# A change to a kernel

A Trainium2 kernel in raw Bass. Each change is traced through the code before it is run; then its result is given, and at the end why.

## The inputs

From the reference program:

~~~python
kernel_name = 'mk_cond_resid_d2_seqx_r4_5b225a'
~~~

The reference program's inputs, by name, type and shape:

~~~text
x: float32 [2, 1024, 256]
cond_1024: float32 [2, 256]
L0_cond_base_layer: float32 [256, 256]
L0_cond_w1: float32 [256, 256]
L0_cond_b1: float32 [256]
L0_cond_w2: float32 [256, 4096]
L0_cond_b2: float32 [4096]
L0_cond_ln_g: float32 [256]
L0_cond_ln_b: float32 [256]
L1_cond_Wx: float32 [256, 256]
L1_cond_Wh: float32 [256, 256]
L1_cond_b: float32 [256]
~~~

## The kernel

This version passes the check below.

~~~python
from contextlib import ExitStack
import numpy as np
import concourse.bass as bass
from concourse import mybir
F32, F16 = mybir.dt.float32, mybir.dt.float16
ACT, ALU = mybir.ActivationFunctionType, mybir.AluOpType
P = 128
NB = 2
T = 1024
D = 256
NM = D // P
RANK = 8
COLS = NM * NB
BLOCK = 32
HALF = BLOCK // 2
NBLOCK = T // BLOCK
SCALE = 256.0
LN_EPS = 1e-5
A, B = 0, 1
def cond_recurrence(nc, x, cond, base, w1, b1, w2, b2, ln_g, ln_b, wx, wh, b, out):
    ctx = ExitStack()
    with ctx:
        def sb(name, shape, dt=F32):
            return ctx.enter_context(nc.sbuf_tensor(name, shape, dt))
        def pb(name, shape, dt=F32):
            return ctx.enter_context(nc.psum_tensor(name, shape, dt))
        def sem(name):
            return ctx.enter_context(nc.semaphore(name))
        ident = sb("ident", [P, P])
        ident16 = sb("ident16", [P, P], F16)
        wh_f = sb("wh_f", [P, NM, D])
        wx_f = sb("wx_f", [P, NM, D])
        base_f = sb("base_f", [P, NM, D])
        w1_f = sb("w1_f", [P, NM, D])
        w2_f = sb("w2_f", [P, NM, 2 * D * RANK])
        wh_s = sb("wh_s", [P, 2, NM, D], F16)
        wx_s = sb("wx_s", [P, 2, NM, D], F16)
        lay_f = sb("lay_f", [P, NB, NM, D])
        lay_s = sb("lay_s", [P, 2, NB, NM, D], F16)
        b_row = sb("b_row", [1, D])
        b_rest = sb("b_rest", [1, D])
        b_parts = sb("b_parts", [1, 3, D], F16)
        b_w = sb("b_w", [P, D], F16)
        ones = sb("ones", [P, HALF * NB], F16)
        cond_r = sb("cond_r", [NB, D])
        cond_n = sb("cond_n", [NB, D])
        cond_c = sb("cond_c", [P, COLS])
        stats = sb("stats", [NB, 6])
        mv = sb("mv", [NB, 2])
        veps = sb("veps", [NB, 1])
        rstd = sb("rstd", [NB, 2])
        warm = sb("warm", [NB, 1])
        vec_r = sb("vec_r", [3 * NM, P])
        vec_c = sb("vec_c", [P, 3, NM])
        ae = sb("ae", [P, NM, NB])
        hid = sb("hid", [P, NM, NB])
        hid_s = sb("hid_s", [P, NM, 2, NB], F16)
        w2_s = sb("w2_s", [P, 2, NM, 2 * D * RANK], F16)
        ab_sum = sb("ab_sum", [P, 4, RANK, NB])
        b2_c = sb("b2_c", [P, 4, RANK])
        ab_f = sb("ab_f", [P, 4, NB, RANK])
        ab_st = sb("ab_st", [P, 4, NB, 4, RANK], F16)
        ab_t = sb("ab_t", [NB * 4 * RANK, 4, P], F16)
        x_in = sb("x_in", [P, P])
        x_f = sb("x_f", [P, BLOCK, NM, NB])
        x_s = sb("x_s", [P, 2, NM, NB, BLOCK], F16)
        y_new = sb("y_new", [P, BLOCK, NM, NB])
        y_cur = sb("y_cur", [P, BLOCK, NM, NB])
        y_s = sb("y_s", [P, 2, BLOCK, NM, NB], F16)
        h_f = sb("h_f", [P, BLOCK, COLS])
        h_pre = sb("h_pre", [P, 2, NM, NB], F16)
        h_rnd = sb("h_rnd", [P, 2, NM, NB], F16)
        h_lo = sb("h_lo", [P, 2, NM, NB], F16)
        o_sum = sb("o_sum", [P, HALF * COLS])
        o_row = sb("o_row", [HALF * COLS, P])
        acc = [pb(f"acc{par}", [P, 512]) for par in range(2)]
        pre = [pb(f"pre{half}", [P, NM, 512]) for half in range(2)]
        p_w = pb("p_w", [P, 512])
        p_f = pb("p_f", [P, 512])
        s_cond, s_vec, s_w1, s_b2, s_base = sem("s_cond"), sem("s_vec"), sem("s_w1"), sem("s_b2"), sem("s_base")
        s_w2 = [sem(f"s_w2_{n}") for n in range(4 * NM)]
        s_wh, s_wx, s_b, s_bw = sem("s_wh"), sem("s_wx"), sem("s_b"), sem("s_bw")
        s_ident = sem("s_ident")
        s_ones = sem("s_ones")
        s_hi = sem("s_hi")
        s_split = sem("s_split")
        s_bparts = sem("s_bparts")
        s_var = sem("s_var")
        s_sqrt = sem("s_sqrt")
        s_norm = sem("s_norm")
        s_turn0 = sem("s_turn0")
        s_condc = sem("s_condc")
        s_vecc = sem("s_vecc")
        s_ae = sem("s_ae")
        s_hmm = sem("s_hmm")
        s_hid = sem("s_hid")
        s_hidhi = sem("s_hidhi")
        s_w2hi = sem("s_w2hi")
        s_w2lo = sem("s_w2lo")
        s_abcol = sem("s_abcol")
        s_abst = sem("s_abst")
        s_abt = sem("s_abt")
        s_abts = sem("s_abts")
        s_lmm = sem("s_lmm")
        s_lay = sem("s_lay")
        s_layhi = sem("s_layhi")
        s_layer = sem("s_layer")
        s_link = sem("s_link")
        s_sum = [sem("s_sumA"), sem("s_sumB")]
        s_presum = [sem("s_presumA"), sem("s_presumB")]
        s_hpre = [sem("s_hpreA"), sem("s_hpreB")]
        s_hrnd = [sem("s_hrndA"), sem("s_hrndB")]
        s_hf = [sem("s_hfA"), sem("s_hfB")]
        s_hlo = [sem("s_hloA"), sem("s_hloB")]
        s_hkeep = [sem("s_hkeepA"), sem("s_hkeepB")]
        s_fill = sem("s_fill")
        s_seed = [sem("s_seed0"), sem("s_seed1")]
        s_xload = sem("s_xload")
        s_xfree = sem("s_xfree")
        s_xturn = sem("s_xturn")
        s_xsplit = sem("s_xsplit")
        s_ymm = sem("s_ymm")
        s_ysplit = sem("s_ysplit")
        s_osum = sem("s_osum")
        s_oturn = sem("s_oturn")
        s_orow = sem("s_orow")
        s_store = sem("s_store")
        s_ofree = sem("s_ofree")
        s_own = sem("s_own")
        W2_PIECES = [(q, k) for q in range(4) for k in range(NM)]
        def tile_of_ab(q):
            return slice(q * P * RANK, (q + 1) * P * RANK)
        x_rows = x.rearrange("b t (m p) -> t m b p", p=P)
        out_rows = out.rearrange("b t (m p) -> t m b p", p=P)
        cols = lambda ap: ap.rearrange("p t m b -> p (t m b)")
        by_step = lambda ap: ap.rearrange("p m b t -> p t m b")
        def take(eng, s, n):
            eng.wait_ge(s, n)
            eng.sem_clear(s)
        PARTS = [(0, 0), (1, 0), (0, 1), (1, 1)]
        LAYER = [(bb, mo, ki, pw, px) for bb in range(NB) for mo in range(NM) for ki in range(NM) for pw, px in PARTS]
        PRODUCTS = [(mo, None, 0, 0) for mo in range(NM)] + [(mo, ki, pw, py) for mo in range(NM) for ki in range(NM)
                                                             for pw, py in PARTS]
        INPUT = sorted(PRODUCTS, key=lambda product: product[0])
        TILES = [(mo, ki) for mo in range(NM) for ki in range(NM)]
        FILL, LAYERS, SEED = 2, 8, 10
        def z_cols(half, u):
            at = (half * (HALF // 2) + u // 2) * COLS
            return slice(at, at + COLS)
        block = ctx.enter_context(nc.Block())
        @block.sync
        def _(sync):
            sync.dma_start(cond_r[:, :], cond).then_inc(s_cond, 16)
            for n, v in enumerate((ln_g, ln_b, b1)):
                sync.dma_start(vec_r[n * NM:(n + 1) * NM, :], v.rearrange("(m p) -> m p", p=P)).then_inc(s_vec, 16)
            sync.dma_start(w1_f[:, :, :], w1.rearrange("(k p) n -> p k n", p=P)).then_inc(s_w1, 16)
            for n, (q, k) in enumerate(W2_PIECES):
                sync.dma_start(w2_f[:, k, tile_of_ab(q)], w2[k * P:(k + 1) * P, tile_of_ab(q)]).then_inc(s_w2[n], 16)
            sync.dma_start(base_f[:, :, :], base.rearrange("(k p) n -> p k n", p=P)).then_inc(s_base, 16)
            sync.dma_start(x_in[:, :], x_rows[0:BLOCK]).then_inc(s_xload, 16)
            sync.dma_start(wh_f[:, :, :], wh.rearrange("(k p) n -> p k n", p=P)).then_inc(s_wh, 16)
            sync.dma_start(wx_f[:, :, :], wx.rearrange("(k p) n -> p k n", p=P)).then_inc(s_wx, 16)
            sync.wait_ge(s_xfree, 1)
            sync.dma_start(x_in[:, :], x_rows[BLOCK:2 * BLOCK]).then_inc(s_xload, 16)
            sync.sem_inc(s_ofree, 1)
            def store(q, t0, more=True):
                sync.wait_ge(s_orow, q + 1)
                sync.dma_start(out_rows[t0], o_row[:, :]).then_inc(s_store, 16)
                sync.wait_ge(s_store, (q + 1) * 16)
                if more:
                    sync.sem_inc(s_ofree, 1)
            with sync.Fori(0, NBLOCK - 2) as i:
                sync.wait_ge(s_xfree, i + 2)
                sync.dma_start(x_in[:, :], x_rows[bass.ds((i + 2) * BLOCK, BLOCK)]).then_inc(s_xload, 16)
                for half in range(2):
                    store(i * 2 + half, bass.ds(i * BLOCK + half * HALF, HALF))
            for q in range(2 * (NBLOCK - 2), 2 * NBLOCK):
                store(q, slice(q * HALF, (q + 1) * HALF), more=q < 2 * NBLOCK - 1)
        @block.gpsimd
        def _(pool):
            nc.gpsimd.memset(ident[:, :], 0.0).then_inc(s_ident, 1)
            nc.gpsimd.memset(ident16[:, :], 0.0).then_inc(s_ident, 1)
            nc.gpsimd.memset(ones[:, :], 1.0).then_inc(s_ones, 1)
            nc.gpsimd.memset(b_w[:, :], 0.0).then_inc(s_ones, 1)
            pool.wait_ge(s_ident, 2)
            for e in (ident, ident16):
                nc.gpsimd.affine_select(out=e[:, :], in_=e[:, :], compare_op=ALU.not_equal, fill=1.0,
                                        base=0, pattern=[[-1, P]], channel_multiplier=1).then_inc(s_ident, 1)
            pool.dma_start(b_row[:, :], b.rearrange("(a n) -> a n", a=1)).then_inc(s_b, 16)
            pool.dma_start(b2_c[:, :, :], b2.rearrange("(q p r) -> p q r", q=4, r=RANK)).then_inc(s_b2, 16)
            def step(n, ins):
                ins.then_inc(s_bparts, 1)
                pool.wait_ge(s_bparts, n)
            pool.wait_ge(s_b, 16)
            step(1, nc.gpsimd.tensor_scalar(b_row[:, :], b_row[:, :], SCALE, None, ALU.mult))
            step(2, nc.gpsimd.tensor_copy(b_parts[:, 0, :], b_row[:, :]))
            step(3, nc.gpsimd.tensor_sub(b_rest[:, :], b_row[:, :], b_parts[:, 0, :]))
            step(4, nc.gpsimd.tensor_copy(b_parts[:, 1, :], b_rest[:, :]))
            step(5, nc.gpsimd.tensor_sub(b_parts[:, 2, :], b_rest[:, :], b_parts[:, 1, :]))
            pool.wait_ge(s_ones, 2)
            pool.dma_start(b_w[0:3, :], b_parts[0:1, :, :]).then_inc(s_bw, 16)
        @block.tensor
        def _(pe):
            def turn_x():
                take(pe, s_xload, 16)
                nc.tensor.transpose(p_w[:, 0:P], x_in[:, :], ident[:, :]).then_inc(s_xturn, 1)
            def turn_out():
                take(pe, s_osum, 1)
                nc.tensor.transpose(p_w[0:HALF * COLS, 0:P], o_sum[:, :], ident[:, :]).then_inc(s_oturn, 1)
            def layer_products(todo):
                py = p_w[:, P:2 * P].rearrange("p (m b t) -> p m b t", m=NM, b=NB)
                for bb, mo, ki, pw, px in todo:
                    last = nc.tensor.matmul(py[:, mo, bb, :], lay_s[:, pw, bb, ki, mo * P:(mo + 1) * P],
                                            x_s[:, px, ki, bb, :], start=(bb, mo, ki, pw, px) == LAYER[0],
                                            stop=True, skip_group_check=True)
                return last
            def input_products(half, todo):
                t = slice(half * HALF, (half + 1) * HALF)
                for mo, ki, pw, py in todo:
                    dst = pre[half][:, mo, 0:HALF * NB]
                    out_channels = slice(mo * P, (mo + 1) * P)
                    if ki is None:
                        last = nc.tensor.matmul(dst, b_w[:, out_channels], ones[:, :], start=True, stop=True,
                                                skip_group_check=True)
                    else:
                        last = nc.tensor.matmul(dst, wx_s[:, pw, ki, out_channels], y_s[:, py, t, ki, :],
                                                start=False, stop=True, skip_group_check=True)
                return last
            def share(todo, n, k):
                return todo[k * n:(k + 1) * n]
            def clear_states(half):
                pe.sem_clear(s_hpre[half])
                pe.sem_clear(s_hrnd[half])
            def chain_step(half, u, last=False):
                par = u % 2
                full = acc[par][:, z_cols(half, u)].rearrange("p (m b) -> p m b", b=NB)
                def onto(dst, pw, mo, ki, h):
                    return nc.tensor.matmul(dst, wh_s[:, pw, ki, mo * P:(mo + 1) * P], h[:, par, ki, :],
                                            start=False, stop=True, skip_group_check=True)
                for ki in range(NM):
                    pe.wait_ge(s_hpre[half], NM * u + ki + 1)
                    for mo in range(NM):
                        for pw in range(2):
                            onto(full[:, mo, :], pw, mo, ki, h_pre)
                if not last:
                    pe.wait_ge(s_hrnd[half], u + 1)
                    for mo in range(NM):
                        for ki in range(NM):
                            done = onto(pre[half][:, mo, u * NB:(u + 1) * NB], 0, mo, ki, h_rnd)
                        done.then_inc(s_presum[half], 1)
                pe.wait_ge(s_hlo[half], u + 1)
                for mo, ki in TILES:
                    done = onto(full[:, mo, :], 0, mo, ki, h_lo)
                done.then_inc(s_sum[half], 1)
            def half_steps(half, first=False, last=False):
                for u in range(HALF):
                    if u >= SEED and u < SEED + 2 and not (last and half == B):
                        take(pe, s_seed[u % 2], 1)
                    chain_step(half, u, last=last and half == B and u == HALF - 1)
                    if u == 1 and not first:
                        turn_out()
                    if FILL <= u < FILL + 3 and not (last and half == B):
                        if u == FILL and half == B:
                            take(pe, s_ysplit, 1)
                        filled = input_products(1 - half, share(INPUT, 6, u - FILL))
                        if u == FILL + 2:
                            filled.then_inc(s_fill, 1)
                    if u == 6 and not first:
                        clear_states(1 - half)
                    if u == 7 and not first:
                        pe.sem_clear(s_hlo[1 - half])
                    if half == A and not last:
                        if u == 5:
                            turn_x()
                        if u == LAYERS:
                            take(pe, s_xsplit, 1)
                        if LAYERS <= u < LAYERS + 5:
                            product = layer_products(share(LAYER, 7, u - LAYERS))
                        if u == LAYERS + 4:
                            product.then_inc(s_ymm, 1)
            pe.wait_ge(s_ident, 4)
            pe.wait_ge(s_cond, 16)
            for k in range(NM):
                nc.tensor.transpose(p_w[:, k * NB:(k + 1) * NB], cond_r[:, k * P:(k + 1) * P], ident[0:NB, 0:NB])
            pe.wait_ge(s_vec, 48)
            nc.tensor.transpose(p_w[:, 64:64 + 3 * NM], vec_r[:, :], ident[0:3 * NM, 0:3 * NM]).then_inc(s_turn0, 1)
            pe.wait_ge(s_norm, 1)
            for k in range(NM):
                last = nc.tensor.transpose(pre[B][:, 0, k * NB:(k + 1) * NB], cond_n[:, k * P:(k + 1) * P],
                                           ident[0:NB, 0:NB])
            last.then_inc(s_turn0, 1)
            pe.wait_ge(s_ae, 1)
            pe.wait_ge(s_w1, 16)
            for mo in range(NM):
                for k in range(NM):
                    last = nc.tensor.matmul(p_w[:, 256 + mo * NB:256 + (mo + 1) * NB], w1_f[:, k, mo * P:(mo + 1) * P],
                                            ae[:, k, :], start=k == 0, stop=k == NM - 1)
            last.then_inc(s_hmm, 1)
            pe.wait_ge(s_hid, 1)
            for n, (q, k) in enumerate(W2_PIECES):
                if n == 6:
                    turn_x()
                for pw, ready in ((0, s_w2hi), (1, s_w2lo)):
                    pe.wait_ge(ready, n + 1)
                    for r in range(RANK):
                        c = 64 + (q * RANK + r) * 2 * NB
                        w = w2_s[:, pw, k, tile_of_ab(q)].rearrange("p (d r) -> p r d", r=RANK)
                        last = nc.tensor.matmul(pre[B][:, 0, c:c + 2 * NB], w[:, r, :],
                                                hid_s[:, k].rearrange("p s b -> p (s b)"),
                                                start=n == 0 and pw == 0 and r == 0, stop=True, skip_group_check=True)
            last.then_inc(s_abcol, 1)
            pe.wait_ge(s_abst, 1)
            for q in range(4):
                last = nc.tensor.matmul(pre[A][0:NB * 4 * RANK, 0, q * P:(q + 1) * P],
                                        ab_st[:, q].rearrange("p b s r -> p (b s r)"), ident16[:, :],
                                        start=q == 0, stop=True, skip_group_check=True)
            last.then_inc(s_abt, 1)
            pe.wait_ge(s_abts, 1)
            for bb in range(NB):
                rows = slice(bb * 4 * RANK, (bb + 1) * 4 * RANK)
                for k in range(NM):
                    last = nc.tensor.matmul(acc[bb][:, k * D:(k + 1) * D], ab_t[rows, k, :],
                                            ab_t[rows, 2:4, :].rearrange("p k d -> p (k d)"), start=k == 0, stop=True,
                                            skip_group_check=True)
                last.then_inc(s_lmm, 1)
            take(pe, s_xsplit, 1)
            for bb in range(NB):
                pe.wait_ge(s_layer, bb + 1)
                product = layer_products([p for p in LAYER if p[0] == bb])
            product.then_inc(s_ymm, 1)
            take(pe, s_ysplit, 1)
            pe.wait_ge(s_split, 2)
            pe.wait_ge(s_bw, 16)
            pe.wait_ge(s_ones, 2)
            input_products(A, INPUT).then_inc(s_fill, 1)
            for par in range(2):
                take(pe, s_seed[par], 1)
            half_steps(A, first=True)
            for _ in range(NBLOCK - 2):
                half_steps(B)
                half_steps(A)
            half_steps(B)
            half_steps(A, last=True)
            half_steps(B, last=True)
            turn_out()
        @block.scalar
        def _(act):
            def give_pre(n, m, src, func, scale):
                nc.scalar.activation(h_pre[:, n % 2, m, :], src, func, scale=scale).then_inc(s_hpre[(n // HALF) % 2], 1)
            def give_h(n, src, func, scale, rounded=True, final=False):
                half = (n // HALF) % 2
                if not final:
                    nc.scalar.activation(p_f[:, 0:COLS], src, func, scale=scale).then_inc(s_hf[half], 1)
                if rounded:
                    nc.scalar.activation(h_rnd[:, n % 2].rearrange("p m b -> p (m b)"), src, func,
                                         scale=scale).then_inc(s_hrnd[half], 1)
                nc.scalar.activation(h_f[:, (n - 1) % BLOCK, :], src, func, scale=scale).then_inc(s_hkeep[half], 1)
            def half_block(half, first=False, last=False):
                for u in range(HALF):
                    final = last and u == HALF - 1
                    n = half * HALF + u + 1
                    if not final:
                        for m in range(NM):
                            act.wait_ge(s_presum[half], NM * u + m + 1)
                            give_pre(n, m, pre[half][:, m, u * NB:(u + 1) * NB], ACT.Tanh, 1.0 / SCALE)
                    act.wait_ge(s_sum[half], u + 1)
                    give_h(n, acc[u % 2][:, z_cols(half, u)], ACT.Tanh, 1.0 / SCALE,
                           rounded=not (last and u >= HALF - 2), final=final)
                    if u == 1 and not first:
                        act.sem_clear(s_presum[1 - half])
                        act.sem_clear(s_sum[1 - half])
            act.wait_ge(s_var, 1)
            nc.scalar.activation(rstd[:, 1:2], veps[:, :], ACT.Sqrt).then_inc(s_sqrt, 1)
            nc.scalar.activation(warm[:, :], veps[:, :], ACT.Gelu)
            act.wait_ge(s_hmm, 1)
            act.wait_ge(s_vecc, 1)
            for m in range(NM):
                for dst in (hid_s[:, m, 0, :], hid[:, m, :]):
                    last = nc.scalar.activation(dst, p_w[:, 256 + m * NB:256 + (m + 1) * NB], ACT.Gelu, bias=vec_c[:, 2, m:m + 1])
            last.then_inc(s_hidhi, 1)
            def high(dst, src, s):
                act.wait_ge(s, 16)
                nc.scalar.activation(dst[:, 0].rearrange("p k n -> p (k n)"),
                                     src[:, :, :].rearrange("p k n -> p (k n)"), ACT.Copy,
                                     scale=SCALE).then_inc(s_hi, 1)
            for n, (q, k) in enumerate(W2_PIECES):
                act.wait_ge(s_w2[n], 16)
                nc.scalar.copy(w2_s[:, 0, k, tile_of_ab(q)], w2_f[:, k, tile_of_ab(q)]).then_inc(s_w2hi, 1)
            high(wh_s, wh_f, s_wh)
            high(wx_s, wx_f, s_wx)
            for bb in range(NB):
                act.wait_ge(s_lay, bb + 1)
                nc.scalar.copy(lay_s[:, 0, bb].rearrange("p k n -> p (k n)"),
                               lay_f[:, bb].rearrange("p k n -> p (k n)")).then_inc(s_layhi, 1)
            act.wait_ge(s_condc, 1)
            for m in range(NM):
                give_pre(0, m, cond_c[:, m * NB:(m + 1) * NB], ACT.Copy, 1.0)
            give_h(0, cond_c[:, :], ACT.Copy, 1.0)
            half_block(A, first=True)
            for _ in range(NBLOCK - 2):
                half_block(B)
                half_block(A)
            half_block(B)
            half_block(A)
            half_block(B, last=True)
        @block.vector
        def _(dve):
            px = p_w[:, 0:P].rearrange("p (t m b) -> p t m b", m=NM, b=NB)
            def split_x_high():
                take(dve, s_xturn, 1)
                nc.vector.tensor_copy(cols(x_f[:, :, :, :]), p_w[:, 0:P]).then_inc(s_xfree, 1)
                nc.vector.tensor_copy(by_step(x_s[:, 0]), px).then_inc(s_own, 1)
            def split_x_low():
                dve.wait_ge(s_own, 1)
                nc.vector.tensor_sub(by_step(x_s[:, 1]), px, by_step(x_s[:, 0])).then_inc(s_xsplit, 1)
            def finish_y():
                take(dve, s_ymm, 1)
                py = p_w[:, P:2 * P].rearrange("p (m b t) -> p t m b", m=NM, b=NB)
                nc.vector.scalar_tensor_tensor(y_new[:, :, :, :], x_f[:, :, :, :], 2.0, py,
                                               ALU.mult, ALU.add).then_inc(s_own, 1)
            def split_y_high():
                dve.wait_ge(s_own, 2)
                nc.vector.tensor_copy(cols(y_s[:, 0]), cols(y_new[:, :, :, :])).then_inc(s_own, 1)
            def split_y_low():
                take(dve, s_own, 3)
                nc.vector.tensor_sub(cols(y_s[:, 1]), cols(y_new[:, :, :, :]), cols(y_s[:, 0])).then_inc(s_ysplit, 1)
            def keep_y():
                nc.vector.tensor_copy(cols(y_cur[:, :, :, :]), cols(y_new[:, :, :, :])).then_inc(s_own, 1)
                take(dve, s_own, 1)
            def sum_out(half):
                steps = slice(half * HALF, (half + 1) * HALF)
                nc.vector.tensor_add(o_sum[:, :], cols(y_cur[:, steps]),
                                     h_f[:, steps, :].rearrange("p t c -> p (t c)")).then_inc(s_osum, 1)
            def row_out():
                take(dve, s_oturn, 1)
                take(dve, s_ofree, 1)
                nc.vector.tensor_copy(o_row[:, :], p_w[0:HALF * COLS, 0:P]).then_inc(s_orow, 1)
            def seed(half, par):
                early = pre[half][:, :, 0:HALF * NB].rearrange("p m (t q b) -> p t q m b", q=2, b=NB)[:, :, par]
                at = half * (HALF // 2) * COLS
                full = acc[par][:, at:at + (HALF // 2) * COLS].rearrange("p (t m b) -> p t m b", m=NM, b=NB)
                nc.vector.tensor_copy(full, early).then_inc(s_seed[par], 1)
            def chain_step(half, u):
                par = u % 2
                dve.wait_ge(s_hf[half], u + 1)
                nc.vector.tensor_sub(h_lo[:, par].rearrange("p m b -> p (m b)"), p_f[:, 0:COLS],
                                     h_pre[:, par].rearrange("p m b -> p (m b)")).then_inc(s_hlo[half], 1)
            def half_steps(half, first=False, last=False):
                for u in range(HALF):
                    chain_step(half, u)
                    if not first:
                        if u == 0:
                            dve.wait_ge(s_hkeep[half], 1)
                            sum_out(1 - half)
                        if u == 1:
                            dve.sem_clear(s_hf[1 - half])
                            dve.sem_clear(s_hkeep[1 - half])
                        if u == 2 and half == A:
                            keep_y()
                        if u == 3:
                            row_out()
                    if SEED - 1 <= u < SEED + 1 and not (last and half == B):
                        if u == SEED - 1:
                            take(dve, s_fill, 1)
                        dve.wait_ge(s_hkeep[half], u + 1)
                        seed(1 - half, (u - 1) % 2)
                    if half == B or last:
                        continue
                    if u == 6:
                        split_x_high()
                    if u == 7:
                        split_x_low()
                    if u == LAYERS + 5:
                        finish_y()
                    if u == LAYERS + 6:
                        split_y_high()
                    if u == LAYERS + 7:
                        split_y_low()
            count = [0]
            def linked(ins):
                count[0] += 1
                ins.then_inc(s_link, 1)
                dve.wait_ge(s_link, count[0])
            dve.wait_ge(s_cond, 16)
            linked(nc.vector.bn_stats(stats[:, :], cond_r[:, :]))
            linked(nc.vector.bn_aggr(mv[:, :], stats[:, :]))
            linked(nc.vector.tensor_scalar(veps[:, :], mv[:, 1:2], LN_EPS, None, ALU.add))
            dve.sem_inc(s_var, 1)
            dve.wait_ge(s_sqrt, 1)
            linked(nc.vector.reciprocal(rstd[:, 0:1], rstd[:, 1:2]))
            linked(nc.vector.tensor_scalar(rstd[:, 1:2], rstd[:, 0:1], rstd[:, 0:1], veps[:, 0:1], ALU.mult, ALU.mult))
            linked(nc.vector.tensor_scalar(rstd[:, 1:2], rstd[:, 1:2], -0.5, 1.5, ALU.mult, ALU.add))
            linked(nc.vector.tensor_mul(rstd[:, 0:1], rstd[:, 0:1], rstd[:, 1:2]))
            nc.vector.tensor_scalar(cond_n[:, :], cond_r[:, :], mv[:, 0:1], rstd[:, 0:1],
                                    ALU.subtract, ALU.mult).then_inc(s_norm, 1)
            dve.wait_ge(s_turn0, 1)
            nc.vector.tensor_copy(cond_c[:, :], p_w[:, 0:COLS]).then_inc(s_condc, 1)
            nc.vector.tensor_copy(vec_c[:, :, :].rearrange("p v m -> p (v m)"),
                                  p_w[:, 64:64 + 3 * NM]).then_inc(s_vecc, 1)
            dve.wait_ge(s_vecc, 1)
            dve.wait_ge(s_turn0, 2)
            for k in range(NM):
                last = nc.vector.tensor_scalar(ae[:, k, :], pre[B][:, 0, k * NB:(k + 1) * NB], vec_c[:, 0, k:k + 1],
                                               vec_c[:, 1, k:k + 1], ALU.mult, ALU.add)
            last.then_inc(s_ae, 1)
            dve.wait_ge(s_hidhi, 1)
            nc.vector.tensor_sub(hid_s[:, :, 1, :], hid[:, :, :], hid_s[:, :, 0, :]).then_inc(s_hid, 1)
            def low(dst, src, n):
                dve.wait_ge(s_hi, n + 1)
                nc.vector.scalar_tensor_tensor(
                    dst[:, 1].rearrange("p k n -> p (k n)"), src[:, :, :].rearrange("p k n -> p (k n)"), SCALE,
                    dst[:, 0].rearrange("p k n -> p (k n)"), ALU.mult, ALU.subtract).then_inc(s_split, 1)
            for n, (q, k) in enumerate(W2_PIECES):
                dve.wait_ge(s_w2hi, n + 1)
                nc.vector.tensor_sub(w2_s[:, 1, k, tile_of_ab(q)], w2_f[:, k, tile_of_ab(q)],
                                     w2_s[:, 0, k, tile_of_ab(q)]).then_inc(s_w2lo, 1)
            split_x_high()
            split_x_low()
            dve.wait_ge(s_b2, 16)
            dve.wait_ge(s_abcol, 1)
            pab = pre[B][:, 0, 64:64 + 4 * RANK * 2 * NB].rearrange("p (c s b) -> p s c b", s=2, b=NB)
            linked(nc.vector.tensor_add(ab_sum[:, :, :, :].rearrange("p q r b -> p (q r) b"), pab[:, 1],
                                        b2_c[:, :, :].rearrange("p q r -> p (q r)").unsqueeze(2)
                                        .broadcast_to([P, 4 * RANK, NB])))
            for bb in range(NB):
                last = nc.vector.tensor_add(ab_f[:, :, bb, :], ab_sum[:, :, :, bb],
                                            pab[:, 0, :, bb].rearrange("p (q r) -> p q r", r=RANK))
            linked(last)
            for ab, (hi, lo) in enumerate(((slice(0, 2), slice(2, 4)), (slice(0, 4, 2), slice(1, 4, 2)))):
                q = slice(2 * ab, 2 * ab + 2)
                st = ab_st[:, q].rearrange("p q b s r -> p (q b) s r")
                full = ab_f[:, q].rearrange("p q b r -> p (q b) r").unsqueeze(2).broadcast_to([P, 2 * NB, 2, RANK])
                linked(nc.vector.tensor_copy(st[:, :, hi, :], full))
                last = nc.vector.tensor_sub(st[:, :, lo, :], full, st[:, :, hi, :])
            last.then_inc(s_abst, 1)
            low(wh_s, wh_f, 0)
            dve.wait_ge(s_abt, 1)
            nc.vector.tensor_copy(ab_t[:, :, :].rearrange("p q d -> p (q d)"),
                                  pre[A][0:NB * 4 * RANK, 0, :]).then_inc(s_abts, 1)
            low(wx_s, wx_f, 1)
            dve.wait_ge(s_base, 16)
            for bb in range(NB):
                dve.wait_ge(s_lmm, bb + 1)
                nc.vector.tensor_add(lay_f[:, bb].rearrange("p k n -> p (k n)"),
                                     base_f[:, :, :].rearrange("p k n -> p (k n)"), acc[bb][:, :]).then_inc(s_lay, 1)
            for bb in range(NB):
                dve.wait_ge(s_layhi, bb + 1)
                nc.vector.tensor_sub(lay_s[:, 1, bb].rearrange("p k n -> p (k n)"),
                                     lay_f[:, bb].rearrange("p k n -> p (k n)"),
                                     lay_s[:, 0, bb].rearrange("p k n -> p (k n)")).then_inc(s_layer, 1)
            finish_y()
            split_y_high()
            split_y_low()
            take(dve, s_fill, 1)
            for par in range(2):
                seed(A, par)
            keep_y()
            half_steps(A, first=True)
            for _ in range(NBLOCK - 2):
                half_steps(B)
                half_steps(A)
            half_steps(B)
            half_steps(A, last=True)
            half_steps(B, last=True)
            dve.wait_ge(s_hkeep[A], 1)
            sum_out(B)
            row_out()
def kernel(x, cond_1024, L0_cond_base_layer, L0_cond_w1, L0_cond_b1, L0_cond_w2, L0_cond_b2, L0_cond_ln_g,
           L0_cond_ln_b, L1_cond_Wx, L1_cond_Wh, L1_cond_b):
    import concourse.bacc as bacc
    from concourse.bass_utils import run_bass_kernel_spmd
    ins = dict(x=x, cond=cond_1024, base=L0_cond_base_layer, w1=L0_cond_w1, b1=L0_cond_b1, w2=L0_cond_w2,
               b2=L0_cond_b2, ln_g=L0_cond_ln_g, ln_b=L0_cond_ln_b, wx=L1_cond_Wx, wh=L1_cond_Wh, b=L1_cond_b)
    nc = bacc.Bacc("TRN2", target_bir_lowering=False, num_devices=1)
    arrays, args = {}, {}
    for name, a in ins.items():
        a = np.ascontiguousarray(a)
        arrays[f"{name}_dram"] = a
        args[name] = nc.dram_tensor(f"{name}_dram", a.shape, mybir.dt.from_np(a.dtype), kind="ExternalInput").ap()
    args["out"] = nc.dram_tensor("out_dram", (NB, T, D), F32, kind="ExternalOutput").ap()
    cond_recurrence(nc, **args)
    r = run_bass_kernel_spmd(nc, [arrays], core_ids=[0])
    return r.results[0]["out_dram"]
~~~

## The check

Each version is built for the chip and then run in the instruction-level simulator with its race detector on. The run must end, and the outputs must be finite and agree with the reference within bounds. A version can fail by a data race, a semaphore race, a deadlock, NaN or inf, wrong values, a read of memory that it has not written, or a refusal by the build. The simulator fills memory that was never written with NaN and refuses most reads of bytes that still belong to an earlier tile.

## Change 1, to the kernel above

~~~diff
--- before.py
+++ after.py
@@ -133,7 +133,6 @@
         x_rows = x.rearrange("b t (m p) -> t m b p", p=P)
         out_rows = out.rearrange("b t (m p) -> t m b p", p=P)
         cols = lambda ap: ap.rearrange("p t m b -> p (t m b)")
-        by_step = lambda ap: ap.rearrange("p m b t -> p t m b")
         def take(eng, s, n):
             eng.wait_ge(s, n)
             eng.sem_clear(s)
@@ -272,11 +271,11 @@
                     if half == A and not last:
                         if u == 5:
                             turn_x()
-                        if u == LAYERS:
+                        if u == LAYERS + 1:
                             take(pe, s_xsplit, 1)
-                        if LAYERS <= u < LAYERS + 5:
-                            product = layer_products(share(LAYER, 7, u - LAYERS))
-                        if u == LAYERS + 4:
+                        if LAYERS < u <= LAYERS + 5:
+                            product = layer_products(share(LAYER, 7, u - LAYERS - 1))
+                        if u == LAYERS + 5:
                             product.then_inc(s_ymm, 1)
             pe.wait_ge(s_ident, 4)
             pe.wait_ge(s_cond, 16)
@@ -405,14 +404,15 @@
             half_block(B, last=True)
         @block.vector
         def _(dve):
-            px = p_w[:, 0:P].rearrange("p (t m b) -> p t m b", m=NM, b=NB)
-            def split_x_high():
+            px = p_w[:, 0:P].rearrange("p (t m b) -> p m b t", m=NM, b=NB)
+            def keep_x():
                 take(dve, s_xturn, 1)
                 nc.vector.tensor_copy(cols(x_f[:, :, :, :]), p_w[:, 0:P]).then_inc(s_xfree, 1)
-                nc.vector.tensor_copy(by_step(x_s[:, 0]), px).then_inc(s_own, 1)
+            def split_x_high():
+                nc.vector.tensor_copy(x_s[:, 0], px).then_inc(s_own, 1)
             def split_x_low():
                 dve.wait_ge(s_own, 1)
-                nc.vector.tensor_sub(by_step(x_s[:, 1]), px, by_step(x_s[:, 0])).then_inc(s_xsplit, 1)
+                nc.vector.tensor_sub(x_s[:, 1], px, x_s[:, 0]).then_inc(s_xsplit, 1)
             def finish_y():
                 take(dve, s_ymm, 1)
                 py = p_w[:, P:2 * P].rearrange("p (m b t) -> p t m b", m=NM, b=NB)
@@ -464,18 +464,20 @@
                             take(dve, s_fill, 1)
                         dve.wait_ge(s_hkeep[half], u + 1)
                         seed(1 - half, (u - 1) % 2)
+                    if half == B and not last and u == 0:
+                        split_y_low()
                     if half == B or last:
                         continue
                     if u == 6:
+                        keep_x()
+                    if u == 7:
                         split_x_high()
-                    if u == 7:
+                    if u == LAYERS:
                         split_x_low()
-                    if u == LAYERS + 5:
+                    if u == LAYERS + 6:
                         finish_y()
-                    if u == LAYERS + 6:
+                    if u == LAYERS + 7:
                         split_y_high()
-                    if u == LAYERS + 7:
-                        split_y_low()
             count = [0]
             def linked(ins):
                 count[0] += 1
@@ -514,6 +516,7 @@
                 dve.wait_ge(s_w2hi, n + 1)
                 nc.vector.tensor_sub(w2_s[:, 1, k, tile_of_ab(q)], w2_f[:, k, tile_of_ab(q)],
                                      w2_s[:, 0, k, tile_of_ab(q)]).then_inc(s_w2lo, 1)
+            keep_x()
             split_x_high()
             split_x_low()
             dve.wait_ge(s_b2, 16)
~~~

### Trace

1. Hunks in order.
 - `by_step` is deleted.
 - PE half A: `take(pe, s_xsplit, 1)` moves from u=8 to u=9. Layer products move from u=8..12 to u=9..13 with share index `u - LAYERS - 1`. The `s_ymm` increment moves to u=13. Buffers: `p_w[:, P:2P]`, `x_s`, `lay_s`.
 - DVE: `px` is viewed in order p m b t. `keep_x` (take `s_xturn`, copy `x_f`, increment `s_xfree`) is split from `split_x_high`. Both x splits use `x_s` without a view.
 - DVE schedule: `keep_x` at A u=6, `split_x_high` at 7, `split_x_low` at 8, `finish_y` at 14, `split_y_high` at 15, `split_y_low` at u=0 of a non-last B.
 - Prologue: `keep_x()` is added before the two splits.

2. Does any use of `by_step` remain? Its printed uses were the two in `split_x_high` and `split_x_low`, both rewritten. `x_rows`, `out_rows` and `cols` stay. No name is left dangling.

3. Do the new operands agree in shape and order? `x_s[:, 0]` is [128, NM=2, NB=2, 32]. `px` from 128 columns "(t m b)" has 32*2*2, permuted to p m b t = [128,2,2,32], strides m 2, b 1, t 4. Element (m,b,t) reads column 4t+2m+b, the same value as before. The output is fp16 in SBUF, and only `px` is in PSUM in each instruction, so the one-PSUM-input limit for VectorE holds in the subtract, where `x_s[:, 0]` is SBUF. The PSUM tensor is only read, so the 4-byte write rule is not touched. All operands start at partition 0.

4. Product shares: LAYER has 2*2*2*4 = 32 entries. At u=9 the index is 0 (entries 0..6), at u=10 it is 1 (7..13), at u=11 2 (14..20), at u=12 3 (21..27), at u=13 4 (28..31). All 32 run once. `LAYER[0]` comes first and has start=True; it clears written bits in the `p_w` bank. Is any other accumulation open in that bank? `turn_x` at u=5 and `turn_out` at u=1 are finished transposes, and clearing takes bits, not data. At u=13 `product` is the last matmul, and PE matmuls complete in program order, so one `s_ymm` increment covers all.

5. Bank `p_w`: who touches it in half A? PE `turn_out` at u=1 gives `s_oturn`; DVE `row_out` reads at u=3. PE `turn_x` at u=5 writes columns 0:128. Is it ordered after `row_out`? PE's `chain_step(5)` waits `s_hlo >= 6`, produced by DVE `chain_step(5)`, which follows `row_out` in the strict DVE queue. DVE then takes `s_xturn` at u=6, and reads the bank at 6, 7 and now 8. The next PE write to it is the first layer product, after `take(pe, s_xsplit, 1)` at u=9. That semaphore rises on completion of `split_x_low`, the last of the three reads. So the wider reading window has no PE write in it.

6. Bank `p_w` on the other side: `finish_y` at u=14 takes `s_ymm` after the u=13 products. PE's next write is `turn_out` in B u=1, after `take(pe, s_osum, 1)`. `sum_out` stands after `finish_y` in the DVE queue, with `split_y_high` waiting `s_own >= 2`, so `finish_y` is complete. Closed. ScalarE touches `p_w` only in the prologue.

7. `s_own` by number. Prologue: `split_x_high` 1, low waits 1, `finish_y` 2, high waits 2 then 3, low takes 3 and clears; `keep_y` 1, cleared. First A: 1 at u=7, wait 1 at u=8, 2 at u=14, wait 2 and 3 at u=15. B u=0: `take(dve, s_own, 3)` to 0. Could `keep_y` come between 3 and the take? Outside the prologue it runs only for `half == A` at u=2, after the B. Middle A: `keep_y` to 1 and 0 at u=2, then 1, 2, 3 as above. Last A: `keep_y` finds 0, as the preceding B is non-last and ran the take; x work is skipped by `last`. Last B skips `split_y_low`, and no A produced for it. The counts balance.

8. Does each y split reach its reader? PE in B at u=2 runs `chain_step(2)`, then `take(pe, s_ysplit, 1)`, then products for A from `y_s`. DVE issues `split_y_low` in B u=0 after `chain_step(0)` and `sum_out`, without needing anything from PE's u=2. The `s_own` wait of 3 means `split_y_high` is complete, so `s_ysplit` covers both halves of `y_s`. Increments: prologue 1, then one per non-last B, 31 of them; takes: prologue, then 31 B passes. Each new increment lies a whole block after the previous clear, tied by the `s_hlo` and `s_hf` handshakes. No two increments can meet one wait.

9. Is `y_s` overwritten while in use? PE reads the second half of the block in A at u=2..4 for `pre[B]`, and `s_fill` rises at u=4. DVE takes `s_fill` at u=9, then writes `y_s[:, 0]` at u=15 and `y_s[:, 1]` at B u=0. Both come later.

10. `y_new` now lives into B u=0. Its next write is `finish_y` in the next A at u=14, and `keep_y` copies it at that A's u=2. `sum_out(A)` at B u=0 reads `y_cur`, still the old block. In A u=0 `sum_out(B)` also reads the old block, before `keep_y`. The contents match the block index.

11. `x_f` and `x_s`: `keep_x` at u=6 overwrites `x_f`, last read by `finish_y` in the previous A (or prologue). `x_s[:, 0]` is rewritten at u=7 and `x_s[:, 1]` at u=8; the earlier layer products ended before the earlier `s_ymm` take. `s_xfree` still rises once per block, after `s_xturn` shows the transpose has read `x_in`, so the sync loads keep their counts.

12. Could the delays lock? PE u=9 waits for DVE u=8 work, which needs `s_hf >= 9` from ACT, fed by PE's `chain_step(8)`, already issued. DVE u=9 takes `s_fill` from u=4, waits `s_hkeep >= 10`, and seeds `acc[0]`; PE takes that at u=10. DVE u=14 needs `s_ymm` from PE u=13, and PE's u=14 step needs only DVE's `chain_step(14)`, issued before `finish_y`. No cycle appears.

13. Prologue: `keep_x`, `split_x_high`, `split_x_low` give the former three instructions in the former order, with `s_xturn` from the `turn_x` at n=6. The first layer products still take `s_xsplit`.

14. Weighing: the riskiest new access is `split_y_low` in B u=0, feeding PE at B u=2; `take(pe, s_ysplit, 1)` with `take(dve, s_own, 3)` closes it. Next is the late `p_w` read at u=8, closed by the `s_xsplit` take at u=9. Arithmetic is unchanged. The forecast is a pass.

Verdict before the run: it passes the check (chance of passing: 95 in 100).

### Result

The version passed the check. It also gave the right result on a Trainium2 chip.

## Why change 1 passed

A near version deadlocked:

~~~text
DeadlockException: Deadlock detected!
simulate(): machine quiescent with 16 timeline(s) still parked — deadlock:
  The program has branches, so an instruction said to be still to come may never run.
  Core 0: DVE is stuck at I-35781 (ISA, kernel.py:138): s_own (Sem171) is 0 and must be >= 3. Everything found on this core that adds to it has run; DVE I-35736 (TensorCopy, kernel.py:428) is the last in program order.
  Core 0: ACT is stuck at I-32093 (Activation, kernel.py:352): s_sumB (Sem144) is 1 and must be >= 2. PE I-23566 (Matmult, kernel.py:237) would add 1, but comes 3 instructions after I-23563, where PE is stuck; 14 more instructions would add to it.
  Core 0: PL is stuck at I
~~~

From that version to this one:

~~~diff
--- before.py
+++ after.py
@@ -465,5 +465,5 @@
                         dve.wait_ge(s_hkeep[half], u + 1)
                         seed(1 - half, (u - 1) % 2)
-                    if half == B and not first and u == 0:
+                    if half == B and not last and u == 0:
                         split_y_low()
                     if half == B or last:
~~~

The change moves `split_y_low()`, which runs `take(dve, s_own, 3)`, from half A into u=0 of the following B. That wait is only met if the A before it ran the x and y work.

The last A runs with `last=True`, so `if half == B or last: continue` skips `split_x_high`, `finish_y` and `split_y_high`. Its `keep_y` at u=2 adds 1 to `s_own` and clears it, which leaves 0. The guard `if half == B and not last and u == 0:` leaves out exactly the B that follows. The 31 other B passes each follow an A that brought `s_own` to 3.

The near version has `not first` there. No B call passes `first`, so that guard excludes nothing and the last B waits too. The message fits: DVE is stuck with `s_own` at 0 against 3, and the last instruction that adds to it is a TensorCopy, likely the one of `keep_y` in the last A. DVE stops after `chain_step(0)`. PE can then finish u=0 of B but likely waits on `s_hlo` at u=1, so ACT sees `s_sumB` at 1 and needs 2.

The rule comes from the code and is confirmed by the message: each wait needs its increments to have been made since the semaphore was last cleared, here by the A pass before it.

The trace in hindsight. The forecast was right. Step 7 decided it: it counted `s_own` through the last A and found that the last B skips the take.

Step 8, "a whole block after the previous clear", is false: the first increment comes 16 steps after the prologue take, and later ones run from B u=2 to the next B u=0, 30 steps.

Step 12, "fed by PE's chain_step(8), already issued", is false: `s_hf >= 9` is state n=8, from ACT's u=7 step, fed by PE's `chain_step(7)`. PE's step 8 itself needs `s_hlo >= 9` from DVE's step 8. Also in step 12, "needs only DVE's chain_step(14)" is false: PE also waits on `s_hpre` and `s_hrnd` from ACT. Step 2 miscounts the uses of `by_step`: there were three, one in `split_x_high` and two in `split_x_low`; all are rewritten, so its conclusion stands.

The result settles the doubt about a lock.

To carry over. When a wait is moved from one half of a software-pipelined loop into the next, count its semaphore through the last pass, and check that the new guard excludes every pass whose producer was skipped.
